# Two masked, gated, banded pair-tensor layers with group and layer norms

A Trainium2 kernel in Tile, and a series of changes to it. Each change is traced through the code, then its result is given.

`layer` is a generator that runs twice, from `x` into `mid_x` and from `mid_x` into `out`, over nine 64-row blocks cut into 18 chunks of 16 steps. Each step handles one unit of eight columns from both column halves: `load` fills a `z` tile of `zp` on `en.sync`, the unit is normalized, transposed on the tensor engine, copied to `zT` by `kept`, projected and gated into `RO`. `left` writes the near-diagonal band to `left_of`, `mix` multiplies it with `RO` in place, and from 29 steps after a chunk starts its outputs pass through `norm`, `gates`, `turned` and `end`. `solve` turns collected statistics into scales every fourth step. The `en` wrappers keep each engine's instructions in program order, while Tile hands out slots (12 in `zp`, 3 banks in `ps` and 2 double banks in `ps2` in the first layer) and adds every wait.

## The inputs

The reference program's inputs, by name, type and shape:

~~~text
x: float32 [1, 512, 512, 64]
L0_conv_src_mask: int32 [1, 512]
L0_conv_norm_scale: float32 [64]
L0_conv_norm_bias: float32 [64]
L0_conv_Wl: float32 [64, 128]
L0_conv_bl: float32 [128]
L0_conv_Wr: float32 [64, 128]
L0_conv_br: float32 [128]
L0_conv_Wlg: float32 [64, 128]
L0_conv_blg: float32 [128]
L0_conv_Wrg: float32 [64, 128]
L0_conv_brg: float32 [128]
L0_conv_Wog: float32 [64, 128]
L0_conv_bog: float32 [128]
L0_conv_out_norm_scale: float32 [128]
L0_conv_out_norm_bias: float32 [128]
L0_conv_Wo: float32 [128, 64]
L0_conv_bo: float32 [64]
L1_conv_src_mask: int32 [1, 512]
L1_conv_norm_scale: float32 [64]
L1_conv_norm_bias: float32 [64]
L1_conv_Wl: float32 [64, 128]
L1_conv_bl: float32 [128]
L1_conv_Wr: float32 [64, 128]
L1_conv_br: float32 [128]
L1_conv_Wlg: float32 [64, 128]
L1_conv_blg: float32 [128]
L1_conv_Wrg: float32 [64, 128]
L1_conv_brg: float32 [128]
L1_conv_Wog: float32 [64, 128]
L1_conv_bog: float32 [128]
L1_conv_out_norm_scale: float32 [128]
L1_conv_out_norm_bias: float32 [128]
L1_conv_Wo: float32 [128, 64]
L1_conv_bo: float32 [64]
~~~

## The kernel

This version passes the check below.

~~~python
from contextlib import ExitStack
import concourse.bass as bass
import concourse.tile as tile
from concourse import mybir
from concourse._compat import with_exitstack
from concourse.masks import make_identity
F32 = mybir.dt.float32
I32 = mybir.dt.int32
AF = mybir.ActivationFunctionType
ALU = mybir.AluOpType
AX = mybir.AxisListType
PSUM = bass.MemoryType.PSUM
DRAM = bass.MemoryType.DRAM
P = 128
WIN = 4
NEAR = 2 * WIN + 1
S = 64
JC = 128
JW = 16
JU = 8
JQ = 4
NU = JC // JU
HB = 8
HA = 16
NA = 3
NB = 32
GN_EPS = 1e-5
LN_EPS = 1e-6
_NAMES = [
    "src_mask", "norm_scale", "norm_bias", "Wl", "bl", "Wr", "br", "Wlg", "blg", "Wrg", "brg",
    "Wog", "bog", "out_norm_scale", "out_norm_bias", "Wo", "bo",
]
def col(v: bass.AP) -> bass.AP:
    return v.rearrange("(p o) -> p o", o=1)
def row(v: bass.AP) -> bass.AP:
    return v.rearrange("(o n) -> o n", o=1)
def mid(v: bass.AP, n: int) -> bass.AP:
    p, c = v.shape
    return v.unsqueeze(1).broadcast_to([p, n, c])
def last(v: bass.AP, n: int) -> bass.AP:
    p, c = v.shape
    return v.unsqueeze(2).broadcast_to([p, c, n])
class Block:
    def __init__(self, s: int, lo: int, hi: int):
        self.s, self.lo, self.hi, self.m = s, lo, hi, hi - lo
def row_blocks(n: int) -> list:
    step = S - 2 * WIN
    starts = list(range(0, n - S, step)) + [n - S]
    blocks, done = [], 0
    for s in starts:
        hi = S if s + S == n else S - WIN
        blocks.append(Block(s, done - s, hi))
        done = s + hi
    return sorted(blocks, key=lambda b: b.m)
@with_exitstack
def tile_two_banded_layers(
    ctx: ExitStack,
    tc: tile.TileContext,
    x: bass.AP,
    layers: list,
    out: bass.AP,
):
    nc = tc.nc
    _, L, _, D = x.shape
    H = layers[0]["Wl"].shape[1]
    x, out = x[0], out[0]
    G = D // 2
    blocks = row_blocks(L)
    LH = L // 2
    const = ctx.enter_context(tc.tile_pool(name="const", bufs=1))
    sm = ctx.enter_context(tc.tile_pool(name="sm", bufs=2))
    dram = ctx.enter_context(tc.tile_pool(name="dram", bufs=1, space=DRAM))
    ps2 = ctx.enter_context(tc.tile_pool(name="ps2", bufs=2, space=PSUM))
    first = ctx.enter_context(ExitStack())
    ps = first.enter_context(tc.tile_pool(name="ps", bufs=3, space=PSUM))
    psa = first.enter_context(tc.tile_pool(name="psa", bufs=1, space=PSUM))
    mid_x = dram.tile([L, L, D], F32, name="mid_x")
    slab = S * (S + 2 * WIN) * HA
    size = H // HA * slab
    left_of = dram.tile([len(blocks), size], F32, name="left_of")
    ident = const.tile([P, P], F32, name="ident")
    make_identity(nc, ident)
    all_ones = const.tile([P, P], F32, name="all_ones")
    nc.vector.memset(all_ones, 1.0)
    ones_row = const.tile([1, P], F32, name="ones_row")
    nc.vector.memset(ones_row, 1.0)
    same = const.tile([P, D], F32, name="same")
    nc.vector.tensor_tensor(same, ident[:, :D], ident[:, D:], ALU.add)
    pair = const.tile([P, G], F32, name="pair")
    nc.vector.tensor_reduce(pair, same.rearrange("p (g t) -> p g t", t=2), AX.X, ALU.add)
    nc.vector.tensor_scalar(
        same.rearrange("p (g t) -> p g t", t=2), last(pair, 2), 1.0 / (2.0 * L * L), None, ALU.mult
    )
    def one_bank():
        return ps.tile([P, 512], F32, tag="ps", name="bank")
    def two_banks():
        return ps2.tile([P, 1024], F32, tag="ps2", name="banks")
    def rsqrt(o: bass.AP, v: bass.AP, vec=nc.vector, e=nc.vector):
        p, n = v.shape
        t, u = (
            sm.tile([P, 3 * NB], F32, tag=f"rsqrt{i}", name="rsqrt", bufs=1)[:p, :n]
            for i in range(2)
        )
        vec.tensor_scalar(
            o.bitcast(I32), v.bitcast(I32), -0.5, float(0x5F3759DF), ALU.mult, ALU.add
        )
        e.tensor_tensor(t, o, o, ALU.mult)
        e.tensor_tensor(t, t, v, ALU.mult)
        e.tensor_scalar(u, t, -10.0 / 3.0, None, ALU.add)
        e.tensor_tensor(t, t, u, ALU.mult)
        e.tensor_scalar(t, t, 5.0, None, ALU.add)
        e.tensor_tensor(o, o, t, ALU.mult)
        e.tensor_tensor(t, o, o, ALU.mult)
        e.tensor_tensor(t, t, v, ALU.mult)
        e.tensor_scalar(t, t, -27.0 / 1024.0, 0.5625, ALU.mult, ALU.add)
        e.tensor_tensor(o, o, t, ALU.mult)
    PARTS = (
        ("right", 2 * H), ("left", 2 * H), ("gate", H), ("Wo", D), ("ob", 1), ("add", 2 * D),
        ("m", LH), ("m2", LH), ("near", NEAR * JQ),
    )
    n_pack = sum(n for _, n in PARTS)
    def views(pack: bass.AP) -> dict:
        r, at = {}, 0
        for nm, n in PARTS:
            r[nm] = pack[:, at : at + n]
            at += n
        return r
    def runs(n0: int, n1: int):
        n = n0
        while n < n1:
            r, k = divmod(n, NEAR)
            m = min(NEAR - k, n1 - n)
            yield n - n0, r, k, m
            n += m
    def strided(v: bass.AP, at: int, *dims) -> bass.AP:
        return bass.AP(tensor=v.tensor, offset=v.offset + at, ap=[list(d) for d in dims])
    def fetch_layer(i: int, w: dict, tmp) -> dict:
        def new(nm: str, shape: list, dt=F32):
            f[nm] = tmp.tile(shape, dt, name=f"{nm}_{i}")
            return f[nm]
        f = {}
        load = nc.scalar.dma_start
        new("raw", [P, 5 * H])
        new("ns", [P, 1])
        new("nb", [P, 1])
        for e in range(2):
            part = slice(e * D, (e + 1) * D)
            for n, nm in enumerate(("r", "rg", "l", "lg", "og")):
                load(f["raw"][part, n * H : (n + 1) * H], w[f"W{nm}"])
            load(f["ns"][part], col(w["norm_scale"]))
            load(f["nb"][part], col(w["norm_bias"]))
        new("brow", [1, 5 * H])
        for n, nm in enumerate(("r", "rg", "l", "lg", "og")):
            load(f["brow"][:, n * H : (n + 1) * H], row(w[f"b{nm}"]))
        load(new("osc", [H, 1]), col(w["out_norm_scale"]))
        load(new("obr", [H, 1]), col(w["out_norm_bias"]))
        load(new("wo", [H, D]), w["Wo"])
        load(new("bo", [1, D]), row(w["bo"]))
        load(new("mi", [1, L], I32), w["src_mask"])
        load(new("mq", [P, JQ], I32), w["src_mask"][0].rearrange("(q r) -> q r", r=JQ))
        nc.gpsimd.memset(new("ci", [P, JQ, NEAR], I32), 0)
        load(f["ci"][1 : P - 1], strided(w["src_mask"], JQ - WIN, (JQ, P - 2), (1, JQ), (1, NEAR)))
        m = w["src_mask"]
        for r in range(JQ):
            load(f["ci"][:1, r, WIN - r :], m[:, : NEAR - WIN + r])
            load(f["ci"][P - 1 :, r, : NEAR - 1 - r], m[:, L - NEAR + 1 + r :])
        return f
    def solve_layer(i: int, f: dict, r: dict, tmp, half: bass.AP):
        raw, brow = f["raw"], f["brow"]
        nc.vector.tensor_scalar(brow, brow, 1.0 / D, None, ALU.mult)
        hb = tmp.tile([P, P], F32, tag="hb", name=f"hb{i}")
        nc.vector.tensor_scalar(hb, half, f["nb"], None, ALU.mult)
        aug = tmp.tile([P, 5 * H], F32, tag="aug", name=f"aug{i}")
        nc.vector.tensor_scalar(aug, raw, f["ns"], None, ALU.mult)
        for nm, lo, hi in (("right", 0, 2), ("left", 2, 4), ("gate", 4, 5)):
            lo, hi = lo * H, hi * H
            pm = one_bank()[:, : hi - lo]
            nc.tensor.matmul(pm, lhsT=half, rhs=aug[:, lo:hi], start=True, stop=True)
            pb = one_bank()[:, : hi - lo]
            nc.tensor.matmul(pb, lhsT=hb, rhs=raw[:, lo:hi], start=True, stop=False)
            nc.tensor.matmul(pb, lhsT=ones_row, rhs=brow[:, lo:hi], start=False, stop=True)
            nc.vector.tensor_tensor(r[nm], aug[:, lo:hi], pm, ALU.subtract)
            nc.vector.tensor_tensor(r[nm], r[nm], pb, ALU.add)
        osc = f["osc"]
        tiny = tmp.tile([H, 1], F32, tag="tiny", name=f"tiny{i}")
        nc.vector.tensor_tensor(tiny, osc, osc, ALU.mult)
        nc.vector.tensor_scalar(tiny, tiny, 1e-37, None, ALU.is_lt)
        keep_os = tmp.tile([H, 1], F32, tag="keep_os", name=f"keep_os{i}")
        nc.vector.tensor_scalar(keep_os, tiny, -1.0, 1.0, ALU.mult, ALU.add)
        nc.vector.tensor_tensor(osc, osc, keep_os, ALU.mult)
        nc.vector.tensor_scalar(tiny, tiny, 1e-18, None, ALU.mult)
        nc.vector.tensor_tensor(osc, osc, tiny, ALU.add)
        inv = tmp.tile([H, 1], F32, tag="inv", name=f"inv{i}")
        nc.vector.reciprocal(inv, osc)
        nc.vector.tensor_tensor(r["ob"], f["obr"], inv, ALU.mult)
        nc.vector.tensor_scalar(r["Wo"], f["wo"], osc, None, ALU.mult)
        pb = one_bank()
        nc.tensor.matmul(pb[:, :D], lhsT=ones_row, rhs=f["bo"], start=True, stop=True)
        add = r["add"].rearrange("p (t c) -> p t c", c=D)
        nc.vector.tensor_copy(add[:, 0, :], pb[:, :D])
        mf = tmp.tile([1, L], F32, tag="mf", name=f"mf{i}")
        nc.vector.tensor_copy(mf, f["mi"])
        pm = one_bank()
        nc.tensor.matmul(pm[:, :L], lhsT=ones_row, rhs=mf, start=True, stop=True)
        for e in range(2):
            part = slice(e * S, (e + 1) * S)
            for o in range(2):
                to = r["m"][part].rearrange("p (c n o k) -> p o c n k", n=JC // 4, o=2, k=2)[:, o]
                of = pm[part, e * LH : (e + 1) * LH].rearrange(
                    "p (c n k o) -> p o c n k", n=JC // 4, o=2, k=2
                )[:, o]
                q = JW // 4
                nc.vector.tensor_copy(to[:, :, :q], of[:, :, JC // 4 - q :])
                nc.vector.tensor_copy(to[:, :, q:], of[:, :, : JC // 4 - q])
        nc.vector.tensor_tensor(r["m2"], r["m"], r["m"], ALU.mult)
        nc.vector.tensor_copy(r["near"].rearrange("p (r k) -> p r k", k=NEAR), f["ci"])
        mq = tmp.tile([P, JQ], F32, tag="mqf", name=f"mqf{i}")
        nc.vector.tensor_copy(mq, f["mq"])
        nc.vector.tensor_tensor(mq, mq, mq, ALU.mult)
        near = r["near"].rearrange("p (r k) -> p r k", k=NEAR)
        nc.vector.tensor_tensor(near, near, last(mq, NEAR), ALU.mult)
    def shifted(i: int, r: dict, tmp):
        add = r["add"].rearrange("p (t c) -> p t c", c=D)
        if i == 0:
            bias = tmp.tile([P, G], F32, name="bias")
            nc.vector.tensor_reduce(
                bias, add[:, 0, :].rearrange("p (g t) -> p g t", t=2), AX.X, ALU.add
            )
            nc.vector.scalar_tensor_tensor(bias, bias, 0.5, total, ALU.mult, ALU.add)
            spread(shift, bias)
        op = ALU.add if i else ALU.subtract
        nc.vector.tensor_tensor(add[:, 0, :], add[:, 0, :], shift, op)
        nc.vector.tensor_copy(add[:, 1, :], add[:, 0, :])
    def spread(o: bass.AP, v: bass.AP):
        nc.vector.tensor_copy(o.rearrange("p (g t) -> p g t", t=2), last(v, 2))
    ga = const.tile([P, D], F32, name="ga")
    gb = const.tile([P, D], F32, name="gb")
    shift = const.tile([P, D], F32, name="shift")
    total = const.tile([P, G], F32, name="total")
    fewer = const.tile([P, 2 * D], F32, name="fewer")
    def group_affine(mean: bass.AP, var: bass.AP, pool):
        ve = pool.tile([P, D], F32, name="g_ve")
        nc.vector.tensor_scalar(ve, var, GN_EPS, None, ALU.add)
        rsqrt(ga, ve)
        nc.vector.scalar_tensor_tensor(gb, mean, -1.0, ga, ALU.mult, ALU.mult)
    def input_stats():
        flat = x.rearrange("h w c -> (h w) c").rearrange("(p n) c -> p n c", p=P)
        per = L * L // P
        nt = min(128, per)
        n_t = per // nt
        with tc.tile_pool(name="gnx", bufs=3) as gx, tc.tile_pool(name="gns", bufs=1) as gs:
            st = gs.tile([P, G, n_t, 6], F32, name="gn_st")
            for t in range(n_t):
                xt = gx.tile([P, nt, D], F32, name="gn_x")
                nc.sync.dma_start(xt, flat[:, t * nt : (t + 1) * nt, :])
                for g in range(G):
                    nc.vector.bn_stats(st[:, g, t, :], xt[:, :, 2 * g : 2 * g + 2])
            mv = gs.tile([P, G, 2], F32, name="gn_mv")
            for g in range(G):
                nc.vector.bn_aggr(mv[:, g, :], st[:, g, :, :].rearrange("p t s -> p (t s)"))
            pm = one_bank()
            mean = gs.tile([P, G], F32, name="gn_mean")
            nc.vector.tensor_copy(mean, mv[:, :, 0])
            nc.tensor.matmul(pm[:, :G], lhsT=all_ones, rhs=mean, start=True, stop=True)
            tot = total
            nc.vector.tensor_scalar(tot, pm[:, :G], 1.0 / P, None, ALU.mult)
            dev = gs.tile([P, G], F32, name="gn_dev")
            nc.vector.tensor_tensor(dev, mean, tot, ALU.subtract)
            nc.vector.tensor_tensor(dev, dev, dev, ALU.mult)
            nc.vector.tensor_tensor(dev, dev, mv[:, :, 1], ALU.add)
            pv = one_bank()
            nc.tensor.matmul(pv[:, :G], lhsT=all_ones, rhs=dev, start=True, stop=True)
            var = gs.tile([P, G], F32, name="gn_var")
            nc.vector.tensor_scalar(var, pv[:, :G], 1.0 / P, None, ALU.mult)
            mc = gs.tile([P, D], F32, name="gn_mc")
            vc = gs.tile([P, D], F32, name="gn_vc")
            spread(mc, tot)
            spread(vc, var)
            group_affine(mc, vc, gs)
    pack = const.tile([P, n_pack], F32, name="pack")
    spare = dram.tile([P, n_pack], F32, name="spare")
    w = views(pack)
    class InOrder:
        def __init__(self, engine):
            self.engine = engine
        def __getattr__(self, name: str):
            f = getattr(self.engine, name)
            return lambda *a, **k: tc.keep_in_program_order(f(*a, **k))
    class en:
        tensor, vector, scalar, gpsimd, sync = map(
            InOrder, (nc.tensor, nc.vector, nc.scalar, nc.gpsimd, nc.sync)
        )
    zp = ctx.enter_context(tc.tile_pool(name="zp", bufs=12))
    class Unit:
        def __init__(self, at: int, blk: Block = None, j: int = 0, near: int = None):
            self.at, self.blk, self.j, self.near = at, blk, j, near
    def load(src: bass.AP, u: Unit):
        u.z = zp.tile([P, JU, D], F32, tag="z", name="z")
        if u.near is None:
            rows = slice(u.blk.s, u.blk.s + S)
            for e, j in enumerate((u.j, LH + u.j)):
                en.sync.dma_start(u.z[e * S : (e + 1) * S], src[rows, j : j + JU, :])
            return
        spans = [(0, u.near, u.near + JU)]
        if u.near + JU > NEAR * JQ:
            spans = [(o, u.near, u.near + JQ) for o in range(0, JU, JQ)]
        for o0, n0, n1 in spans:
            for o, r, k, m in runs(n0, n1):
                z = u.z[:, o0 + o : o0 + o + m, :].rearrange("q m c -> q (m c)")
                at, q0, q1 = r * (L + 1) + k - WIN, 0, P
                pieces = []
                if r == 0 and k < WIN:
                    q0, g = 1, min(m, WIN - k)
                    pieces = [(0, 0, g, 0), (0, g, m, at + g)]
                if r == JQ - 1 and k + m > WIN + 1:
                    q1, g = P - 1, max(0, WIN + 1 - k)
                    end = (P - 1) * JQ * (L + 1) + at
                    pieces = [(P - 1, 0, g, end), (P - 1, g, m, L * L - m)]
                en.sync.dma_start(
                    z[q0:q1],
                    strided(
                        src, (q0 * JQ * (L + 1) + at) * D, (JQ * (L + 1) * D, q1 - q0), (1, m * D)
                    ),
                )
                for q, g0, g1, a in pieces:
                    if g0 < g1:
                        en.sync.dma_start(
                            z[q : q + 1, g0 * D : g1 * D],
                            strided(src, a * D, (D, 1), (1, (g1 - g0) * D)),
                        )
    def affine(u: Unit, engine):
        engine.tensor_tensor(u.z, u.z, mid(ga, JU), ALU.mult)
        engine.tensor_tensor(u.z, u.z, mid(gb, JU), ALU.add)
    def inner_stats(u: Unit, st: bass.AP, k: int):
        en.vector.bn_stats(st[:, k, :], u.z[:, 2 * k : 2 * k + 2, :].rearrange("p t c -> p c t"))
    def inner_norm(u: Unit):
        z = u.z.rearrange("p (k t) c -> p k t c", t=2)
        m = u.mean.unsqueeze(3).broadcast_to([P, JU // 2, 2, D])
        en.gpsimd.tensor_tensor(z, z, m, ALU.subtract)
        en.gpsimd.tensor_tensor(u.z, u.z, last(u.rs, D), ALU.mult)
    def transposed(u: Unit):
        if u.near is None and u.at > NU:
            u.pt = [two_banks().rearrange("c (n x) -> c n x", n=2)[:, :, : JU // 2 * S]]
            halves = [u.pt[0][:, n] for n in range(2)]
        else:
            halves = [one_bank()[:, : JU // 2 * S] for n in range(2)]
            u.pt = [h.unsqueeze(1) for h in halves]
        for k in range(JU // 2):
            for n in range(2):
                part = slice(n * S, (n + 1) * S)
                en.tensor.transpose(
                    halves[n][:, k * S : (k + 1) * S],
                    u.z[part, 2 * k : 2 * k + 2, :].rearrange("p j c -> p (j c)"),
                    ident[part, part],
                )
    def kept(u: Unit):
        u.t = ztp.tile([P, JU // 2, P], F32, tag="zT", name="zT")
        to = u.t.rearrange("c k (n p) -> c n k p", n=2)
        for n, pt in enumerate(u.pt):
            en.scalar.activation(
                to[:, n : n + pt.shape[1]], pt.rearrange("c n (k p) -> c n k p", p=S),
                AF.Identity, bias=1.0,
            )
        if u.near is None:
            en.sync.dma_start(later[u.at], u.t)
    def place(k: int, e: int) -> int:
        return k // 2 * 4 + 2 * e + k % 2
    def projected(u: Unit, q: int, w: bass.AP):
        pr = two_banks().rearrange("p (e k h) -> p e k h", e=2, k=JQ // 2)
        for k in range(JQ // 2):
            for e in range(2):
                part = slice(e * D, (e + 1) * D)
                en.tensor.matmul(
                    pr[:, e, k, :], lhsT=u.t[part, q // 2 + k, :], rhs=w[part],
                    start=True, stop=True,
                )
        return pr
    def right(u: Unit, q: int, w: dict):
        pr = projected(u, q, w["right"]).rearrange("p e k h -> p (e k) h")
        sg = wk.tile([P, JQ, H], F32, tag="sg", name="sg", bufs=2)
        en.scalar.activation(sg, pr[:, :, H:], AF.Sigmoid)
        en.vector.tensor_tensor(
            RO[:, :, u.c + q : u.c + q + JQ, :],
            pr[:, :, :H].rearrange("p j (h t) -> p h j t", t=2),
            sg.rearrange("p j (h t) -> p h j t", t=2), ALU.mult,
        )
    def left(u: Unit, q: int, w: dict):
        n0 = u.near + q
        pr = projected(u, q, w["left"])
        sg = wk.tile([P, JQ, H], F32, tag="sg", name="sg", bufs=2)
        sl = sg.rearrange("p j h -> p (j h)").rearrange("p (s j x) -> p s j x", j=JQ, x=HA)
        sv = sl.rearrange("p s (k e) x -> p e k s x", e=2)
        for e in range(2):
            en.scalar.activation(
                sv[:, e], pr[:, e, :, H:].rearrange("p k (s x) -> p k s x", x=HA), AF.Sigmoid
            )
        near = w["near"][:, n0 : n0 + JQ].unsqueeze(1).unsqueeze(3)
        en.gpsimd.tensor_tensor(sl, sl, near.broadcast_to([P, H // HA, JQ, HA]), ALU.mult)
        for e in range(2):
            en.vector.tensor_tensor(
                sv[:, e], pr[:, e, :, :H].rearrange("p k (s x) -> p k s x", x=HA), sv[:, e],
                ALU.mult,
            )
        for o, r, k, m in runs(n0, n0 + JQ):
            for n, b in enumerate(blocks):
                q0 = b.s // JQ
                at = n * size + (r * (S + 2 * WIN + 1) + k) * HA
                en.sync.dma_start(
                    strided(
                        left_of, at, (JQ * (S + 2 * WIN + 1) * HA, S // JQ), (slab, H // HA),
                        (1, m * HA),
                    ),
                    sl[q0 : q0 + S // JQ, :, o : o + m, :].rearrange("q s j x -> q s (j x)"),
                )
    def take_left(n: int, h: int) -> bass.AP:
        A = lp.tile([P, S, HA], F32, tag="A", name="A")
        at = n * size + h * slab + WIN * HA
        for e in range(2):
            en.sync.dma_start(
                A[e * S : (e + 1) * S].rearrange("p i h -> p (i h)"),
                strided(left_of, at, ((S + 2 * WIN) * HA, S), (1, S * HA)),
            )
        return A
    def mix(c: int, A: bass.AP, h0: int):
        j0 = c % 2 * (JC - JW)
        R = RO[:, :, j0 : j0 + JC, :]
        pb = two_banks()
        ph = pb.rearrange("i (h j) -> i h j", j=JC)
        for turn in range(2):
            for h in range(HB // 2):
                for e in range(2):
                    part = slice(e * S, (e + 1) * S)
                    hh = (turn ^ e) * (HB // 2) + h
                    en.tensor.matmul(
                        ph[part, hh, :], lhsT=A[part, :, h0 % HA + hh],
                        rhs=R[part, (h0 + hh) // 2, :, hh % 2],
                        start=True, stop=True,
                    )
        q = HB // 4
        for n in range(2):
            o = R[:, h0 // 2 + n * q : h0 // 2 + (n + 1) * q]
            v = pb.rearrange("i (h t j) -> i h j t", t=2, j=JC)[:, n * q : (n + 1) * q]
            if n == 0:
                en.scalar.copy(o, v)
            else:
                en.vector.tensor_copy(o, v)
    class Out:
        def __init__(self, blk: Block, u: Unit, m: int):
            self.blk, self.at, self.j, self.c, self.m = blk, u.at, u.j, u.c, m
    def out_stats(o: Out, st: bass.AP, k: int):
        en.vector.bn_stats(
            st[:, k, :],
            RO[:, :, o.c + 2 * k : o.c + 2 * k + 2, :].rearrange("p h j t -> p h t j"),
        )
    def solve(w: dict, ins: list, outs: list, sti, sto):
        ni, no = len(ins) * JU, len(outs) * JU
        v = sm.tile([P, 3 * NB], F32, tag="var", name="var", bufs=1)[:, : ni + no]
        r = sm.tile([P, 3 * NB], F32, tag="rs", name="rs", bufs=3)[:, : ni + no]
        if ni:
            en.vector.tensor_scalar(
                v[:, :ni].rearrange("p (k t) -> p k t", t=2), sti[:, : ni // 2, 2::3],
                1.0 / D, LN_EPS, ALU.mult, ALU.add,
            )
            for n, u in enumerate(ins):
                u.rs = r[:, n * JU : (n + 1) * JU]
        if no:
            js = slice(outs[0].m, outs[0].m + no)
            vo = v[:, ni:]
            en.vector.scalar_tensor_tensor(
                vo.rearrange("p (k t) -> p k t", t=2), sto[:, :, 2::3], 1.0 / H,
                w["m2"][:, js].rearrange("p (k t) -> p k t", t=2), ALU.mult, ALU.mult,
            )
            en.vector.tensor_scalar(vo, vo, LN_EPS, None, ALU.add)
            nm = sm.tile([P, NB], F32, tag="nm", name="nm")[:, :no]
            en.vector.tensor_scalar(
                nm.rearrange("p (k t) -> p k t", t=2), sto[:, :, 1::3], -1.0, None, ALU.mult
            )
        rsqrt(r, v, en.vector, en.gpsimd)
        if no:
            ro = r[:, ni:]
            en.gpsimd.tensor_tensor(ro, ro, w["m"][:, js], ALU.mult)
            en.gpsimd.tensor_tensor(nm, nm, ro, ALU.mult)
            for n, o in enumerate(outs):
                o.rs, o.nm = ro[:, n * JU : (n + 1) * JU], nm[:, n * JU : (n + 1) * JU]
    def norm(o: Out):
        o.on = onp.tile([P, JU, H], F32, tag="on", name="on")
        for j in range(JU):
            en.scalar.activation(
                o.on[:, j, :].rearrange("p (h t) -> p h t", t=2), RO[:, :, o.c + j, :],
                AF.Identity, bias=o.nm[:, j : j + 1], scale=o.rs[:, j : j + 1],
            )
    def recall(o: Out):
        o.t = ztg.tile([P, JU // 2, P], F32, tag="zg", name="zg")
        en.sync.dma_start(o.t, later[o.at])
    def gates(o: Out, w: dict):
        b = o.blk
        n = 2 * JQ * b.m
        pgs = [one_bank()[:, :n].rearrange("h (k p) -> h k p", p=b.m) for e in range(2)]
        for e, pg in enumerate(pgs):
            part = slice(e * D, (e + 1) * D)
            en.tensor.matmul(
                pg, lhsT=w["gate"][part],
                rhs=o.t[part].rearrange("c k (e p) -> c (k e) p", e=2)[:, :, b.lo : b.hi],
                start=True, stop=True,
            )
        g = gp.tile([H, 4 * JQ * (S - WIN)], F32, tag="gate", name="gate")
        for e, pg in enumerate(pgs):
            en.scalar.activation(
                g[:, e * n : (e + 1) * n].rearrange("h (k p) -> h k p", p=b.m), pg, AF.Sigmoid
            )
        o.g = g[:, : 2 * n].rearrange("h (x n p) -> h n x p", n=2, p=b.m)
    def turned(o: Out, w: dict):
        b = o.blk
        pts = [one_bank().rearrange("h (x p) -> h x p", p=S) for n in range(2)]
        for e in range(2):
            for k in range(JQ):
                for n, pt in enumerate(pts):
                    part = slice(n * S, (n + 1) * S)
                    en.tensor.transpose(
                        pt[:, e * JQ + k, :], o.on[part, place(k, e), :], ident[part, part]
                    )
        for n, pt in enumerate(pts):
            en.vector.scalar_tensor_tensor(
                ZH[(2 * o.n + n) % len(ZH)][:, :, : b.m], pt[:, :, b.lo : b.hi], w["ob"],
                o.g[:, n], ALU.add, ALU.mult,
            )
    def rows_of(v: bass.AP, o: Out, e: int):
        b, j = o.blk, e * LH + o.j
        return v[b.s + b.lo : b.s + b.hi, j : j + JU, :].rearrange("p (k t) c -> p k (t c)", t=2)
    def fetch(src: bass.AP, o: Out, w: dict, n: int):
        o.n, o.xr = n, XR[n % len(XR)]
        for e in range(2):
            en.sync.dma_start(o.xr[e * S : e * S + o.blk.m, :, 1 : 1 + 2 * D], rows_of(src, o, e))
    def biased(o: Out, w: dict, stats: bool):
        n = S + o.blk.m
        f = o.xr[:n, :, 1 : 1 + 2 * D]
        add = fewer if stats and o.blk.m < S - WIN else w["add"]
        en.gpsimd.tensor_tensor(f, f, mid(add[:n], JU // 2), ALU.add)
    def end(dst: bass.AP, o: Out, w: dict):
        m = o.blk.m
        po = one_bank().rearrange("i (j c) -> i j c", c=D)
        for k in range(JQ):
            for e in range(2):
                for n in range(2):
                    en.tensor.matmul(
                        po[n * S : (n + 1) * S, 2 * k + e, :],
                        lhsT=ZH[(2 * o.n + n) % len(ZH)][:, e * JQ + k, :], rhs=w["Wo"],
                        start=True, stop=True,
                    )
        f = o.xr[: S + m, :, 1 : 1 + 2 * D]
        en.vector.tensor_tensor(
            f, po[: S + m].rearrange("i (k t) c -> i k (t c)", t=2), f, ALU.add
        )
        for e in range(2):
            en.sync.dma_start(rows_of(dst, o, e), o.xr[e * S : e * S + m, :, 1 : 1 + 2 * D])
    def sums(o: Out, first: bool, final: bool):
        n = S + o.blk.m
        for k in range(JU // 2):
            for t in range(2):
                en.tensor.matmul(
                    acc[t * D : (t + 1) * D], lhsT=o.xr[:n, k, 1 + t * D : 1 + (t + 1) * D],
                    rhs=o.xr[:n, k, t * (D + 1) : (t + 1) * (D + 1)],
                    start=first and k == 0, stop=final and k == JU // 2 - 1,
                )
    def layer(src: bass.AP, dst: bass.AP, w: dict, stats: bool, then=None):
        per = LH // JC
        n_chunks = len(blocks) * per
        LAG = NU + 14
        own = NU - JW // JU
        units, outs, lefts, mixes, looks, slabs = {}, {}, {}, {}, {}, {}
        free = NA * [NU - 2]
        for c in range(n_chunks):
            b, t0 = blocks[c // per], (c + 1) * NU
            for k in range(NU):
                t = c * NU + k
                units[t] = u = Unit(t, blk=b, j=c % per * JC + k * JU)
                j = k * JU if c % 2 == 0 else (JC + k * JU if k < own else JC - JW + (k - own) * JU)
                u.c = j
            for f in range(NU):
                o = outs[c * NU + LAG + f] = Out(
                    b, units[c * NU + (f + own) % NU], c % per * JC + f * JU
                )
                looks.setdefault(t0 + (8 + f if f > 3 else 10 + f // 2), []).append(o)
            step = [t0 + n for n, k in enumerate((2, 1, 2, 2, 1, 2, 1, 2, 2, 1)) for _ in range(k)]
            for n, t in enumerate(step):
                mixes.setdefault(t, []).append((c, n * HB))
            for h in range(H // HA):
                slabs.setdefault(free[-NA], []).append((c, h))
                free.append(step[(h + 1) * (HA // HB) - 1] + 1)
        for n in range(0, NEAR * JQ, JU):
            t = 3 + n // JU * 2
            lefts[t] = Unit(t, near=n)
        first_t, last_t = min(outs), max(outs)
        def inputs(t: int) -> list:
            return [d[t] for d in (units, lefts) if t in d]
        loads, affines, inners = {}, {}, {}
        count = [1, 1, 2, 1, 1, 1, 2, 1, 1, 1, 1, 0, 1, 1, 1, 0]
        ahead = {}
        done = -5 - NU
        for t in range(-7 - NU, n_chunks * NU):
            for _ in range(count[t % NU]):
                ahead[done + 7] = t
                done += 1
        for t in range(n_chunks * NU):
            for u in inputs(t):
                loads.setdefault(ahead[t] - 2, []).append(u)
                affines.setdefault(ahead[t], []).append(u)
                inners.setdefault(ahead[t] + 1, []).append((t, u))
        early = [u for t in sorted(loads) for u in loads[t] if u.near is None and u.at < 7]
        for u in early:
            load(src, u)
        yield
        A, sti, sto, then_affine = {}, {}, None, []
        for t in range(min(loads), last_t + 3):
            if then and t == max(units) + 2:
                then()
            for u in loads.get(t, []):
                if u not in early:
                    load(src, u)
            if t + 1 in outs:
                fetch(src, outs[t + 1], w, t + 1)
            for c, h in slabs.get(t, []):
                A[c, h] = take_left(c // per, h)
            if t + 2 in outs:
                recall(outs[t + 2])
            looking = []
            for o in looks.get(t, []):
                if sto is None:
                    sto = sm.tile([P, NB // 2, 6], F32, tag="sto", name="sto"), []
                st, os = sto
                n = len(os) * (JU // 2)
                looking += [(o, st[:, n : n + JU // 2, :], k) for k in range(JU // 2)]
                os.append(o)
            for v in looking[:3]:
                out_stats(*v)
            for u in affines.pop(t, []):
                affine(u, en.vector if u.at < NU + 4 else en.gpsimd)
            if t % 4 == 3 and t > NU:
                then_affine = affines.pop(t + 1, [])
            todo = []
            for at, u in inners.get(t, []):
                key = (at + 2) // 4
                if key not in sti:
                    sti[key] = sm.tile([P, 3 * NB // 4, 6], F32, tag="sti", name="sti", bufs=3), []
                st, us = sti[key]
                n = len(us) * (JU // 2)
                u.mean = st[:, n : n + JU // 2, 1::3]
                todo += [(u, st[:, n : n + JU // 2, :], k) for k in range(JU // 2)]
                us.append(u)
            if t in units:
                right(units[t], 0, w)
            for v in looking[3:5]:
                out_stats(*v)
            if t in outs:
                gates(outs[t], w)
            if t in units:
                right(units[t], JQ, w)
            if t in lefts:
                for q in range(0, min(JU, NEAR * JQ - lefts[t].near), JQ):
                    left(lefts[t], q, w)
            for u in inputs(t + 2):
                inner_norm(u)
            if t in outs:
                turned(outs[t], w)
            for u in inputs(t + 1):
                transposed(u)
                kept(u)
            if t in outs:
                biased(outs[t], w, stats)
            for v in looking[5:]:
                out_stats(*v)
            for v in todo:
                inner_stats(*v)
            if t - 1 in outs:
                end(dst, outs[t - 1], w)
            if stats and t - 2 in outs:
                sums(outs[t - 2], t - 2 == first_t, t - 2 == last_t)
            if t % 4 == 3:
                st, us = sti.pop((t + 5) // 4, (None, []))
                so, os = sto or (None, [])
                sto = None
                for u in then_affine:
                    affine(u, en.gpsimd)
                then_affine = []
                if us or os:
                    solve(w, us, os, st, so)
            if t + 1 in outs:
                norm(outs[t + 1])
            for n, (c, h0) in enumerate(mixes.get(t, [])):
                mix(c, A[c, h0 // HA], h0)
    class Slices:
        def __init__(self, t: bass.AP):
            self.t, self.at = t.rearrange("p j h -> p (j h)"), 0
        def tile(self, shape: list, dtype, name: str, tag: str = None) -> bass.AP:
            n = shape[1] * (shape[2] if len(shape) > 2 else 1)
            v = self.t[:, self.at : self.at + n]
            self.at += n
            return v.rearrange("p (i c) -> p i c", i=shape[1]) if len(shape) > 2 else v
    def mid_stats(sm):
        sums = sm.tile([P, 2], F32, tag="t_sums", name="t_sums")
        sq = sm.tile([P, D], F32, tag="t_sq", name="t_sq")
        for t, at in enumerate((0, D)):
            part, c = slice(t * D, (t + 1) * D), slice(1 - t, 1 - t + D)
            nc.vector.tensor_copy(sums[part, 0:1], acc[part, at : at + 1])
            nc.vector.tensor_tensor(sq[part], acc[part, c], ident[part, part], ALU.mult)
        nc.vector.tensor_reduce(sums[:, 1:2], sq, AX.X, ALU.add)
        rhs = sm.tile([P, 2, D], F32, tag="t_rhs", name="t_rhs")
        for i in range(2):
            nc.vector.tensor_scalar(rhs[:, i, :], same, sums[:, i : i + 1], None, ALU.mult)
        pm = one_bank()[:, : 2 * D]
        nc.tensor.matmul(
            pm, lhsT=all_ones, rhs=rhs.rearrange("p i c -> p (i c)"), start=True, stop=True
        )
        ev = sm.tile([P, 2 * D], F32, tag="t_ev", name="t_ev")
        nc.vector.tensor_copy(ev, pm)
        var = sm.tile([P, D], F32, tag="t_var", name="t_var")
        nc.vector.tensor_tensor(var, ev[:, :D], ev[:, :D], ALU.mult)
        nc.vector.tensor_tensor(var, ev[:, D:], var, ALU.subtract)
        nc.vector.tensor_scalar(var, var, 0.0, None, ALU.max)
        group_affine(ev[:, :D], var, sm)
    two = layer(mid_x, out, w, False)
    one = layer(x, mid_x, w, True, lambda: next(two))
    with tc.tile_pool(name="setup", bufs=1) as tmp:
        half = tmp.tile([P, P], F32, name="half")
        nc.vector.memset(half, 0.0)
        for e in range(2):
            nc.vector.memset(half[e * D : (e + 1) * D, e * D : (e + 1) * D], 1.0 / D)
        nothing = tmp.tile([P, S * (S + 2 * WIN) // 2], F32, name="nothing")
        nc.gpsimd.memset(nothing, 0.0)
        got = [fetch_layer(i, v, tmp) for i, v in enumerate(layers)]
        later_pack = tmp.tile([P, n_pack], F32, name="later_pack")
        for i, (f, r) in enumerate(zip(got, (w, views(later_pack)))):
            solve_layer(i, f, r, tmp, half)
        input_stats()
        next(one)
        z = left_of.rearrange("b (p n) -> (b p) n", n=S * (S + 2 * WIN) // 2)
        for n in range(0, z.shape[0], P):
            nc.scalar.dma_start(z[n : n + P], nothing[: min(P, z.shape[0] - n)])
        for i, r in enumerate((w, views(later_pack))):
            shifted(i, r, tmp)
        nc.scalar.dma_start(spare, later_pack)
        nc.vector.tensor_copy(fewer, w["add"])
        for to, m in ((fewer, S - 2 * WIN), (w["add"], S - WIN)):
            for e in range(2):
                nc.scalar.dma_start(to[e * S + m : (e + 1) * S], nothing[: S - m, : 2 * D])
    keep = ctx.enter_context(tc.tile_pool(name="keep", bufs=1))
    RO = keep.tile([P, H // 2, 2 * JC - JW, 2], F32, name="RO")
    XR = [keep.tile([P, JU // 2, 2 * D + 2], F32, name=f"XR{i}") for i in range(4)]
    for t in XR:
        nc.vector.memset(t, 0.0)
        for at in (0, 2 * D + 1):
            nc.vector.memset(t[:, :, at : at + 1], 1.0)
    ZH = [keep.tile([H, 2 * JQ, S], F32, name=f"ZH{i}") for i in range(4)]
    for t in ZH:
        nc.gpsimd.memset(t, 0.0)
    acc = psa.tile([P, 512], F32, name="acc")[:, : D + 1]
    later = dram.tile([len(blocks) * LH // JU, P, JU // 2, P], F32, name="later")
    ztp = ctx.enter_context(tc.tile_pool(name="ztp", bufs=2))
    ztg = ctx.enter_context(tc.tile_pool(name="ztg", bufs=2))
    lp = ctx.enter_context(tc.tile_pool(name="lp", bufs=NA))
    wk = ctx.enter_context(tc.tile_pool(name="wk", bufs=3))
    onp = ctx.enter_context(tc.tile_pool(name="onp", bufs=1))
    gp = ctx.enter_context(tc.tile_pool(name="gp", bufs=1))
    next(one, None)
    nc.sync.dma_start(pack, spare)
    mid_stats(Slices(onp.tile([P, JU, H], F32, tag="on", name="on")))
    first.close()
    ps = ctx.enter_context(tc.tile_pool(name="ps_all", bufs=4, space=PSUM))
    next(two, None)
_INS = ["x"] + [f"L{i}_conv_{n}" for i in range(2) for n in _NAMES]
def build(arrays):
    import concourse.bacc as _bacc
    nc = _bacc.Bacc("TRN2", target_bir_lowering=False, num_devices=1)
    aps = {}
    for name in _INS:
        a = arrays[f"in_{name}_dram"]
        aps[name] = nc.dram_tensor(
            f"in_{name}_dram", a.shape, mybir.dt.from_np(a.dtype), kind="ExternalInput"
        ).ap()
    out = nc.dram_tensor("out_0_dram", aps["x"].shape, F32, kind="ExternalOutput").ap()
    layers = [{n: aps[f"L{i}_conv_{n}"] for n in _NAMES} for i in range(2)]
    with tile.TileContext(nc) as tc:
        tile_two_banded_layers(tc, aps["x"], layers, out)
    return nc
def kernel(**inputs):
    import numpy as _np
    from concourse.bass_utils import run_bass_kernel_spmd as _run
    arrays = {f"in_{n}_dram": _np.ascontiguousarray(inputs[n]) for n in _INS}
    nc = build(arrays)
    r = _run(nc, [arrays], core_ids=[0])
    return r.results[0]["out_0_dram"]
~~~

## The check

Each version is built for the chip and then run in the instruction-level simulator with its race detector on. The run must end, and the outputs must be finite and agree with the reference within bounds. A version can fail by a data race (a PSUM bank conflict among them), a semaphore race, a deadlock, NaN or inf, wrong values, a read of memory that it has not written, or a refusal by the build. The simulator fills memory that was never written with NaN and refuses most reads of bytes that still belong to an earlier tile. Tile gives a tile its slot at its first write; tiles of one tag take their slots in the order in which the code first writes them, while other ready work may be reordered; a deadlock over slots is found when the kernel is built.

## Change 1, to the kernel above

~~~diff
--- before.py
+++ after.py
@@ -544,7 +544,7 @@
                 for n in range(2):
                     en.tensor.matmul(
                         po[n * S : (n + 1) * S, 2 * k + e, :],
-                        lhsT=ZH[(2 * o.n + n) % len(ZH)][:, e * JQ + k, :], rhs=w["Wo"],
+                        lhsT=ZH[(2 * o.n + e) % len(ZH)][:, 2 * k + n, :], rhs=w["Wo"],
                         start=True, stop=True,
                     )
         f = o.xr[: S + m, :, 1 : 1 + 2 * D]
~~~

The change makes `end` pick its `lhsT` from `ZH` with `e` choosing the buffer and `2 * k + n` the slice, where `n` and `e * JQ + k` did so before. Two things are to be checked: whether each `ZH` slice that `end` reads holds the rows and column that `turned` wrote for that `po` region, and whether both `ZH` buffers of an `Out` stay intact until `end` has read them.

`turned` transposes `o.on[part, place(k, e), :]` into `pt[:, e * JQ + k, :]` and stores that in `ZH[(2 * o.n + n) % len(ZH)]`. `right` puts column `q + 2 * k + e` of a unit at `RO` position `q + 2 * e + k`, and `place` undoes this. So buffer `n` holds column half `n`, and its slice `e * JQ + k` holds column `2 * k + e`. `end` fills `po[n * S : (n + 1) * S, 2 * k + e, :]`, the region of exactly that half and column.

The new line reads buffer `e`, slice `2 * k + n`. For n=0, k=0, e=1 it takes column 0 of half 1 where column 1 of half 0 is due. The indices agree only if n = e and 2k + n = 4e + k, which holds at (n, e, k) = (0, 0, 0) and (1, 1, 3): 2 of 16 regions.

`o.n` is the step, so both expressions name the same buffer pair. `end` reads it in step t+1, and `turned` rewrites it in step t+2, ordered behind that read. The buffers stay intact, but 14 of 16 regions are stored with another column's product.

Verdict: it gives wrong values.

Result: the version gave wrong values.

~~~text
output 0 (1, 512, 512, 64): relative error 2.923e-01 (under 2e-2 is asked for); farthest at (0, 396, 246, 45): 1.5641024112701416 for -0.20426571369171143
~~~

## Change 2, to the kernel above

~~~diff
--- before.py
+++ after.py
@@ -569,6 +569,7 @@
         own = NU - JW // JU
         units, outs, lefts, mixes, looks, slabs = {}, {}, {}, {}, {}, {}
         free = NA * [NU - 2]
+        look = [n for n, k in zip(range(10, 25), (5, 5, 6, 3, 3, 3, 7) + 8 * (4,)) for _ in range(k)]
         for c in range(n_chunks):
             b, t0 = blocks[c // per], (c + 1) * NU
             for k in range(NU):
@@ -580,7 +581,8 @@
                 o = outs[c * NU + LAG + f] = Out(
                     b, units[c * NU + (f + own) % NU], c % per * JC + f * JU
                 )
-                looks.setdefault(t0 + (8 + f if f > 3 else 10 + f // 2), []).append(o)
+                for k in range(JU // 2):
+                    looks.setdefault(t0 + look[f * (JU // 2) + k], []).append((o, k))
             step = [t0 + n for n, k in enumerate((2, 1, 2, 2, 1, 2, 1, 2, 2, 1)) for _ in range(k)]
             for n, t in enumerate(step):
                 mixes.setdefault(t, []).append((c, n * HB))
@@ -594,11 +596,11 @@
         def inputs(t: int) -> list:
             return [d[t] for d in (units, lefts) if t in d]
         loads, affines, inners = {}, {}, {}
-        count = [1, 1, 2, 1, 1, 1, 2, 1, 1, 1, 1, 0, 1, 1, 1, 0]
+        count = [1, 1, 2, 1, 2, 1, 1, 2, 1, 1, 1, 0, 1, 1, 0, 0]
         ahead = {}
-        done = -5 - NU
+        done = -4 - NU
         for t in range(-7 - NU, n_chunks * NU):
-            for _ in range(count[t % NU]):
+            for _ in range(1 if 0 <= t < NU else count[t % NU]):
                 ahead[done + 7] = t
                 done += 1
         for t in range(n_chunks * NU):
@@ -624,22 +626,23 @@
             if t + 2 in outs:
                 recall(outs[t + 2])
             looking = []
-            for o in looks.get(t, []):
+            for o, k in looks.get(t, []):
                 if sto is None:
                     sto = sm.tile([P, NB // 2, 6], F32, tag="sto", name="sto"), []
                 st, os = sto
-                n = len(os) * (JU // 2)
-                looking += [(o, st[:, n : n + JU // 2, :], k) for k in range(JU // 2)]
-                os.append(o)
+                if k == 0:
+                    os.append(o)
+                n = (len(os) - 1) * (JU // 2)
+                looking.append((o, st[:, n : n + JU // 2, :], k))
             for v in looking[:3]:
                 out_stats(*v)
             for u in affines.pop(t, []):
                 affine(u, en.vector if u.at < NU + 4 else en.gpsimd)
-            if t % 4 == 3 and t > NU:
+            if t % 4 == 0 and t > NU:
                 then_affine = affines.pop(t + 1, [])
             todo = []
             for at, u in inners.get(t, []):
-                key = (at + 2) // 4
+                key = (at + 1) // 4
                 if key not in sti:
                     sti[key] = sm.tile([P, 3 * NB // 4, 6], F32, tag="sti", name="sti", bufs=3), []
                 st, us = sti[key]
@@ -675,8 +678,8 @@
                 end(dst, outs[t - 1], w)
             if stats and t - 2 in outs:
                 sums(outs[t - 2], t - 2 == first_t, t - 2 == last_t)
-            if t % 4 == 3:
-                st, us = sti.pop((t + 5) // 4, (None, []))
+            if t % 4 == 0:
+                st, us = sti.pop((t + 4) // 4, (None, []))
                 so, os = sto or (None, [])
                 sto = None
                 for u in then_affine:
~~~

The change spreads `out_stats` over steps by column pair, alters `count` and the start of `done`, and moves `solve` from `t % 4 == 3` to `t % 4 == 0`. Two things are to be checked: whether every `sti` and `sto` entry is written before its `solve` and that `solve` precedes `inner_norm` and `norm`, and whether the `z` tiles live at once fit the 12 slots of `zp`.

`look` gives each chunk 64 entries, four per `Out`. Outputs 0–3, 4–7, 8–11 and 12–15 get their statistics by steps t0+12, t0+16, t0+20 and t0+24, and `solve` runs late in those steps. A group fills 16 `sto` entries, and `norm` of its first output comes one step after. For inputs, the `solve` at t pops units t+3 to t+6. The running sum of `count` never falls below the step count, so `ahead[u]` ≤ u-7 and the statistics run by u-6 ≤ t; `inner_norm` runs in step u-2 ≥ t+1. Four units and two lefts fill 24 `sti` entries.

A `z` tile is held from step `ahead[u] - 2`, or for units 0–6 from before the first step, to `transposed` in step u-1. Units 0–8 and lefts 3, 5, 7 take 12 slots. The seven loads of steps 0–4 take slots freed by the transposes of steps -1 to 4, each in its own step or before; left 3's stores precede unit 13 on `en.sync`. Units 14–23 load in step u-9 onto slots freed earlier. From unit 24 the slot is unit u-12's, freed in step u-13; the load comes in step u-12 or later.

Verdict: it passes the check.

Result: the version passed the check.

## Change 3, on top of change 2

~~~diff
--- before.py
+++ after.py
@@ -600,7 +600,7 @@
         ahead = {}
         done = -4 - NU
         for t in range(-7 - NU, n_chunks * NU):
-            for _ in range(1 if 0 <= t < NU else count[t % NU]):
+            for _ in range(count[t % NU]):
                 ahead[done + 7] = t
                 done += 1
         for t in range(n_chunks * NU):
@@ -753,6 +753,7 @@
         nc.vector.memset(t, 0.0)
         for at in (0, 2 * D + 1):
             nc.vector.memset(t[:, :, at : at + 1], 1.0)
+    dummy = keep.tile([P, 256], F32, name="dummy"); nc.vector.memset(dummy, 0.0)
     ZH = [keep.tile([H, 2 * JQ, S], F32, name=f"ZH{i}") for i in range(4)]
     for t in ZH:
         nc.gpsimd.memset(t, 0.0)
~~~

The change applies `count[t % NU]` at every step, the first `NU` included, and adds a zeroed `dummy` tile of 256 columns to `keep`. Two things are to be checked: whether the `z` tiles of `units` and `lefts` loaded in those steps find `zp` slots without a circular wait, and whether the pools opened from `keep` onward still fit in SBUF with `dummy`.

With `count` applied from step 0, `ahead[14]` is 5, so unit 14 loads in step 3. Before it, units 0–13 and lefts 3, 5, 7, 9, 11 wrote 19 `z` tiles. The transposes through unit 5's in step 4 free seven, which leaves all 12 slots held, and the next to go is left 5, transposed after unit 5 in step 4.

`en.sync` keeps program order, and by the Trainium skill, "DMA: Bandwidth & Descriptors", a wait is taken on the issuing sequencer. So step 3's stores by `left` stand behind unit 14, and both `sg` slots stay held by left 3. In step 4 the Sigmoid of `right(units[t], 0, w)` needs an `sg` slot and stops `en.scalar`, with `kept` of unit 5 behind it. Unit 5 therefore keeps two of the three `ps` banks and left 5 gets one, lacking its second. Its `z` is never freed and unit 14 never loads: the circle is closed.

The printed tiles take 210,400 bytes per partition; `dummy` adds 1,024, under about 212,800, so space is no obstacle. The circle remains.

Verdict: it deadlocks.

Result: the version deadlocked.

~~~text
DeadlockException: Deadlock detected!
Tile sg_1428 (needed by I-1429, InstActivation from kernel.py::288) is waiting for a slot of tag 'sg' (without tag= or offset=, a tile's tag is its name) of pool 'wk' (bufs=2); all of that tag's slots are held by sg_1350, sg_1370.
Tile bank_1456 (needed by I-1458, InstMatmult from kernel.py::288) is waiting for a slot of tag 'ps' of pool 'ps' (bufs=3); all of that tag's slots are held by bank_1441, bank_1442, bank_1455.
Tile z_1322 (needed by I-1323, InstDMACopy from kernel.py::288) is waiting for a slot of tag 'z' (without tag= or offset=, a tile's tag is its name) of pool 'zp' (bufs=12); all of that tag's slots are held by z_1068, z_1116, z_1119, z_1128, z_1147, z_1150, z_1153, z_1208, z_1211, z_1261, z_1264, z_955.
[cut]
~~~

## Change 4, on top of change 2

~~~diff
--- before.py
+++ after.py
@@ -600,7 +600,7 @@
         ahead = {}
         done = -4 - NU
         for t in range(-7 - NU, n_chunks * NU):
-            for _ in range(1 if 0 <= t < NU else count[t % NU]):
+            for _ in range(count[t % NU]):
                 ahead[done + 7] = t
                 done += 1
         for t in range(n_chunks * NU):
~~~

The change drops the special case of one advance per step for `0 <= t < NU`, so `ahead` follows `count[t % NU]` throughout. Two things are to be checked: whether the 12 `zp` slots suffice for the `z` tiles held while `lefts` and `units` are both loaded, and whether each unit's `inner_stats` in the first chunk fall before the `solve` that pops its `sti` entry.

`ahead` now gives unit 11 step 3, units 12 and 13 step 4, and unit 14 step 5; `load` runs two steps before, so unit 14 loads in step 3. It is the twentieth `z` tile, after units 0–13 and five lefts. Eight must be gone, in the order 0, 1, 2, 3, left 3, 4, 5, left 5, and left 5's transposes come in step 4.

In step 4 the tensor engine transposes unit 5 into two `ps` banks, then left 5 takes the third and needs a fourth. A bank returns only through `kept` of unit 5, which on `en.scalar` follows the Sigmoid of `right(units[t], 0, w)`. That Sigmoid writes an `sg` tile, and both `sg` slots hold left 3's products of step 3. They are freed by the stores to `left_of`, which `en.sync` issues after unit 14's load. Load, transposes, `kept`, Sigmoid and stores wait on one another in a ring.

The statistics are in order: the running sum of `count` never lags the step, so `ahead[u]` ≤ u-7, and `inner_stats` in step `ahead[u] + 1` precedes the `solve` that pops its entry. The build still cannot place unit 14.

Verdict: it deadlocks.

Result: the version deadlocked.

~~~text
DeadlockException: Deadlock detected!
Tile sg_1426 (needed by I-1427, InstActivation from kernel.py::288) is waiting for a slot of tag 'sg' (without tag= or offset=, a tile's tag is its name) of pool 'wk' (bufs=2); all of that tag's slots are held by sg_1348, sg_1368.
Tile bank_1454 (needed by I-1456, InstMatmult from kernel.py::288) is waiting for a slot of tag 'ps' of pool 'ps' (bufs=3); all of that tag's slots are held by bank_1439, bank_1440, bank_1453.
Tile z_1320 (needed by I-1321, InstDMACopy from kernel.py::288) is waiting for a slot of tag 'z' (without tag= or offset=, a tile's tag is its name) of pool 'zp' (bufs=12); all of that tag's slots are held by z_1066, z_1114, z_1117, z_1126, z_1145, z_1148, z_1151, z_1206, z_1209, z_1259, z_1262, z_955.
[cut]
~~~
